# A change to a kernel

A Trainium2 kernel in Tile for eight cores. Each change is traced through the code before it is run; then its result is given, and at the end why.

## The inputs

From the reference program:

~~~python
kernel_name = 'mk_decoder_postln_d1_seqx_r8_ac1edb'
~~~

The reference program's inputs, by name, type and shape, before any split over the cores:

~~~text
x: bfloat16 [32, 128, 128]
ctx_1024: bfloat16 [32, 128, 128]
L0_attn_Wq: bfloat16 [128, 1024]
L0_attn_Wk: bfloat16 [128, 1024]
L0_attn_Wv: bfloat16 [128, 1024]
L0_attn_Wo: bfloat16 [1024, 128]
L0_attn_betas: bfloat16 [1, 16, 1, 64]
L0_xattn_Wq: bfloat16 [128, 128]
L0_xattn_Wk: bfloat16 [128, 128]
L0_xattn_Wv: bfloat16 [128, 128]
L0_ffn_Wg: bfloat16 [128, 8]
L0_ffn_bg: bfloat16 [8]
L0_ffn_W1: bfloat16 [8, 128, 512]
L0_ffn_b1: bfloat16 [8, 512]
L0_ffn_W2: bfloat16 [8, 512, 128]
L0_ffn_b2: bfloat16 [8, 128]
~~~

## The kernel

This version passes the check below.

~~~python
import numpy as np
import concourse.bass as bass
from concourse import mybir
F32 = mybir.dt.float32
BF = mybir.dt.bfloat16
FH = mybir.dt.float16
ALU = mybir.AluOpType
ACTF = mybir.ActivationFunctionType
AX = mybir.AxisListType
PSB = {"ps0": 3, "ps1": 4}
FILL = 0
def input_shard_spec():
    return {
        "x": (("core_a", "core_b", "hbm"), None, None),
        "ctx_1024": (("core_a", "core_b", "hbm"), None, None),
    }
def _tables():
    pos = np.arange(128.0)
    sv = (np.arange(0, 128, 2) + 0.4 * 128) / (1.4 * 128)
    sc = sv[None, :] ** (pos / 512.0)[:, None]
    fr = 1.0 / 10000.0 ** (np.arange(64) / 64.0)
    si, co = np.sin(pos[:, None] * fr), np.cos(pos[:, None] * fr)
    dup = lambda t: np.repeat(t, 2, axis=-1).T
    d = pos[None, :] - pos[:, None]
    dec = np.where(d >= 0, 0.96875 ** np.maximum(d, 0), 0.0)
    perm = np.concatenate([np.arange(0, 128, 2), np.arange(1, 128, 2)])
    return np.concatenate(
        [np.eye(128), dup(co * sc)[:, perm], dup(si * sc)[:, perm], dup(co / sc), dup(si / sc), dec[:, perm], np.eye(128) - 1.0 / 128], axis=1
    ).astype(np.float32)
def kernel(tc, ins, outs):
    nc = tc.nc
    V, A, G, PE, SP = nc.vector, nc.scalar, nc.gpsimd, nc.tensor, nc.sync
    out = outs[0]
    x, ctx = ins["x"], ins["ctx_1024"]
    tabs = nc.inline_tensor(_tables())
    vscr = nc.dram_tensor("vscr", [4, 128, 1024], FH)
    pools = [tc.sbuf_pool(name="const", bufs=1), tc.sbuf_pool(name="work", bufs=2), tc.psum_pool(name="ps", bufs=4)]
    with pools[0] as cp, pools[1] as wp, pools[2] as pp:
        def ct(shape, dt, name):
            return cp.tile(shape, dt, name=name, tag=name)
        cur = [0]
        lastpe = [None]
        def wt(shape, dt, name, bufs=1):
            name = "%s_%d" % (name, cur[0])
            return wp.tile(shape, dt, name=name, tag=name, bufs=bufs)
        def mm(*a, **k):
            lastpe[0] = PE.matmul(*a, **k)
            return lastpe[0]
        def ps(shape, dt=F32, which=None):
            t = "ps%d" % (cur[0] if which is None else which)
            return pp.tile(shape, dt, name=t, tag=t, bufs=PSB[t])
        bank = pp.tile([128, 512], F32, name="bank", tag="bank", bufs=1)
        x_sb = ct([128, 4, 128], BF, "x_sb")
        SP.dma_start(out=x_sb[:], in_=x.rearrange("b t d -> t b d"))
        wk = ct([128, 1024], BF, "wk")
        A.dma_start(out=wk[:], in_=ins["L0_attn_Wk"][:, :])
        wq = ct([128, 1024], BF, "wq")
        SP.dma_start(out=wq[:], in_=ins["L0_attn_Wq"][:, :])
        wv = ct([128, 1024], BF, "wv")
        A.dma_start(out=wv[:], in_=ins["L0_attn_Wv"][:, :])
        betr = ct([128, 8, 64], BF, "betr")
        betT = ct([128, 16], BF, "betT")
        bview = ins["L0_attn_betas"][:, :, :, :].rearrange("a (h f) b v -> f (a b h) v", f=2)
        for f in range(2):
            SP.dma_start(out=betr[64 * f:64 * f + 64], in_=bview[f].unsqueeze(0).to_broadcast([64, 8, 64]))
        for c in range(2):
            SP.dma_start(out=betT[64 * c:64 * c + 64, :], in_=ins["L0_attn_betas"][:, :, :, :].rearrange("a h b v -> v (a b h)"))
        idb = ct([128, 128], BF, "idb")
        G.memset(idb[:], 1.0)
        G.affine_select(out=idb[:], in_=idb[:], pattern=[[-1, 128]], compare_op=ALU.is_equal, fill=0.0, base=0, channel_multiplier=1)
        sel = ct([128, 2], FH, "sel")
        G.memset(sel[:], 0.0)
        G.memset(sel[0:64, 0:1], 1.0)
        G.memset(sel[64:128, 1:2], 1.0)
        mhalf = ct([128, 2], F32, "mhalf")
        G.memset(mhalf[:], -0.5)
        io8 = ct([128, 8], F32, "io8")
        G.iota(io8[:], pattern=[[-1, 8]], base=8, channel_multiplier=0, allow_small_or_imprecise_dtypes=True)
        b2p = ct([128, 128], BF, "b2p")
        G.memset(b2p[:], 0.0)
        mk = [ct([128, 2, 128], BF, "mk%d" % e) for e in range(2)]
        for e in range(2):
            G.memset(mk[e][:], 0.0)
            G.memset(mk[e][:, :, 8:9], 1.0)
        x2h = [ct([128, 2, 128], BF, "x2h%d" % e) for e in range(2)]
        for e in range(2):
            G.memset(x2h[e][:, :, 0:1], 1.0)
        wz = ct([128, 256], BF, "wz")
        V.memset(wz[:], 0.0)
        def fill(n):
            for k in range(n):
                mm(bank[:, 256:512], lhsT=wz[:, 0:128], rhs=wz[:], start=True, stop=True)
        fill(10)
        warm = ct([128, 1], F32, "warm")
        A.activation(out=warm[:], in_=mhalf[:, 0:1], func=ACTF.Exp)
        xT = ct([128, 4, 128], BF, "xT")
        p = ps([128, 4, 128], BF)
        for b in range(4):
            PE.transpose(p[:, b, :], x_sb[:, b, :], idb[:])
        V.tensor_copy(out=xT[:], in_=p[:])
        V2 = [ct([128, 2, 16, 64], FH, "V2%d" % e) for e in range(2)]
        Vs = [ct([128, 2, 16, 64], FH, "Vs%d" % e) for e in range(2)]
        omg = ct([128, 8, 64], FH, "omg")
        gT = ct([128, 16], F32, "gT")
        L = {}
        def late_loads():
            L["ctx"] = ct([128, 4, 128], BF, "ctx_sb")
            SP.dma_start(out=L["ctx"][:], in_=ctx.rearrange("b t d -> t b d"))
            xw = L["xw"] = ct([128, 3, 128], BF, "xw")
            for i, n in enumerate(["Wq", "Wk", "Wv"]):
                SP.dma_start(out=xw[:, i, :], in_=ins["L0_xattn_" + n][:, :])
            tb = L["tb"] = ct([128, 7, 128], F32, "tb")
            SP.dma_start(out=tb[:], in_=tabs[:, :].rearrange("p (i n) -> p i n", i=7))
            wo = L["wo"] = ct([128, 16, 128], BF, "wo")
            for c in range(2):
                SP.dma_start(out=wo[64 * c:64 * c + 64, :, :], in_=ins["L0_attn_Wo"][:, :].rearrange("(j v) d -> v j d", v=64))
            wg = L["wg"] = ct([128, 8], BF, "wg")
            SP.dma_start(out=wg[:], in_=ins["L0_ffn_Wg"][:, :])
            bgb = L["bgb"] = ct([128, 8], BF, "bgb")
            SP.dma_start(out=bgb[:], in_=ins["L0_ffn_bg"][:].partition_broadcast(128))
            SP.dma_start(out=b2p[0:8, :], in_=ins["L0_ffn_b2"][:, :])
        def late_loads2():
            w1b = L["w1b"] = ct([128, 8, 512], BF, "w1b")
            SP.dma_start(out=w1b[:], in_=ins["L0_ffn_W1"][:, 0, :].unsqueeze(0).to_broadcast([128, 8, 512]))
            w1 = L["w1"] = ct([128, 8, 512], BF, "w1")
            SP.dma_start(out=w1[:], in_=ins["L0_ffn_W1"][:, :, :].rearrange("e d h -> d e h"))
            w2 = L["w2"] = ct([128, 8, 4, 128], BF, "w2")
            for e8 in range(8):
                SP.dma_start(out=w2[:, e8], in_=ins["L0_ffn_W2"][e8].rearrange("(c p) d -> p c d", p=128))
        def wprep():
            for q in range(8):
                G.tensor_tensor(out=L["w1"][:, q], in0=L["w1"][:, q], in1=L["w1b"][:, q], op=ALU.subtract)
            SP.dma_start(out=L["w1"][0:1], in_=ins["L0_ffn_b1"][:, :].unsqueeze(0))
        def gates():
            A.activation(out=gT[:], in_=betT[:], func=ACTF.Tanh, scale=0.5)
            A.activation(out=omg[:], in_=betr[:], func=ACTF.Tanh, scale=0.5)
            V.tensor_scalar(out=gT[:], in0=gT[:], scalar1=0.5, scalar2=0.5, op0=ALU.mult, op1=ALU.add)
            V.tensor_scalar(out=omg[:], in0=omg[:], scalar1=-0.5, scalar2=0.5, op0=ALU.mult, op1=ALU.add)
        def vproj(e):
            for c in range(2):
                b = 2 * c + e
                vsb = wt([128, 1024], FH, "vsb%d" % c)
                for hf in range(2):
                    pvv = ps([128, 512])
                    mm(pvv[:], lhsT=xT[:, b, :], rhs=wv[:, hf * 512:(hf + 1) * 512], start=True, stop=True)
                    A.copy(out=vsb[:, hf * 512:(hf + 1) * 512], in_=pvv[:])
                SP.dma_start(out=vscr[b], in_=vsb[:])
                L["vload"] = SP.dma_start(out=V2[e][:, c], in_=vscr[b].rearrange("t f -> (t f)").rearrange("(u p v) -> p u v", p=128, v=64))
                yield
        def vscale(e):
            for c in range(2):
                for n in range(2):
                    L["vs"] = G.tensor_tensor(out=Vs[e][:, c, n * 8:n * 8 + 8], in0=V2[e][:, c, n * 8:n * 8 + 8], in1=omg[:], op=ALU.mult)
        def xkv():
            xw, tb = L["xw"], L["tb"]
            cT = ct([128, 4, 128], BF, "cT")
            p = ps([128, 4, 128], BF)
            for b in range(4):
                PE.transpose(p[:, b, :], L["ctx"][:, b, :], idb[:])
            A.copy(out=cT[:], in_=p[:])
            yield
            wqr = ct([128, 2, 128], F32, "wqr")
            G.tensor_copy(out=wqr[:, 0, :], in_=xw[:, 0, :])
            wkr = ct([128, 128], BF, "wkr")
            for src, dst in ((xw[:, 0, :], wqr[:, 1, :]), (xw[:, 1, :], wkr[:])):
                s2 = src.rearrange("p (i two) -> p i two", two=2)
                d2 = dst.rearrange("p (i two) -> p i two", two=2)
                G.tensor_scalar(out=d2[:, :, 0], in0=s2[:, :, 1], scalar1=-1.0, scalar2=None, op0=ALU.mult)
                G.tensor_copy(out=d2[:, :, 1], in_=s2[:, :, 0])
            wqf = L["wqf"] = ct([128, 2, 128], F32, "wqf")
            pw = ps([128, 256])
            mm(pw[:], lhsT=tb[:, 6, :], rhs=wqr[:].rearrange("p i d -> p (i d)"), start=True, stop=True)
            A.copy(out=wqf[:].rearrange("p i d -> p (i d)"), in_=pw[:])
            wgf = L["wgf"] = ct([128, 8], F32, "wgf")
            G.tensor_copy(out=wgf[:], in_=L["wg"][:])
            bgf = L["bgf"] = ct([128, 8], F32, "bgf")
            G.tensor_copy(out=bgf[:], in_=L["bgb"][:])
            yield
            khT = L["khT"] = ct([128, 4, 128], F32, "khT")
            cf = cT[:].rearrange("p b t -> p (b t)")
            pks = wt([128, 2, 4, 128], F32, "pks")
            for i, w in enumerate((xw[:, 1, :], wkr[:])):
                pk = ps([128, 512])
                mm(pk[:], lhsT=w, rhs=cf, start=True, stop=True)
                A.copy(out=pks[:, i].rearrange("p b t -> p (b t)"), in_=pk[:])
            yield
            tmpk = wt([128, 4, 128], F32, "tmpk")
            G.tensor_tensor(out=khT[:], in0=pks[:, 0], in1=tb[:, 3, :].unsqueeze(1).to_broadcast([128, 4, 128]), op=ALU.mult)
            G.tensor_tensor(out=tmpk[:], in0=pks[:, 1], in1=tb[:, 4, :].unsqueeze(1).to_broadcast([128, 4, 128]), op=ALU.mult)
            G.tensor_tensor(out=khT[:], in0=khT[:], in1=tmpk[:], op=ALU.add)
            vh = L["vh"] = ct([128, 4, 128], F32, "vh")
            pv = ps([128, 4, 128])
            for b in range(4):
                mm(pv[:, b, :], lhsT=cT[:, b, :], rhs=xw[:, 2, :], start=True, stop=True)
            A.copy(out=vh[:], in_=pv[:])
            yield
        fl = lambda t: t[:].rearrange("p t j -> p (t j)")
        S = [dict(), dict()]
        marks = []
        def unit(t, c, u, f):
            o = u * 128 + f * 64
            return t[64 * c:64 * c + 64, o:o + 64]
        def a_proj(e):
            d = S[e]
            T = d["T"] = {}
            d["sk"] = wt([128, 2048], FH, "sk")
            d["sq"] = wt([128, 2048], FH, "sq")
            E = {}
            for nm, W in (("q", wq), ("k", wk)):
                T[nm] = wt([128, 128, 16], FH, nm + "T")
                for g in range(4):
                    p = ps([128, 4, 128])
                    for jj in range(4):
                        j = g * 4 + jj
                        for c in range(2):
                            mm(p[64 * c:64 * c + 64, jj, :], lhsT=W[:, j * 64:(j + 1) * 64], rhs=xT[:, 2 * c + e, :], start=True, stop=True)
                    o = T[nm][:, :, g * 4:(g + 1) * 4].rearrange("p t j -> p j t")
                    if g != 2:
                        d["lastE"] = A.copy(out=o, in_=p[:])
                    else:
                        d["lastT"] = V.tensor_copy(out=o, in_=p[:])
                    if g % 2:
                        yield
            yield from a_elu(e, "q", d["sq"])
        def a_elu(e, nm, dst):
            d = S[e]
            E = wt([128, 2048], BF, nm + "e")
            t = fl(d["T"][nm])
            for o in range(0, 2048, 1024):
                os_ = slice(o, o + 1024)
                A.activation(out=E[:, os_], in_=t[:, os_], func=ACTF.Exp)
                V.tensor_scalar(out=dst[:, os_], in0=t[:, os_], scalar1=0.0, scalar2=None, op0=ALU.max)
                V.tensor_scalar(out=E[:, os_], in0=E[:, os_], scalar1=1.0, scalar2=None, op0=ALU.min)
                add = G if nm == "k" else V
                add.tensor_tensor(out=dst[:, os_], in0=E[:, os_], in1=dst[:, os_], op=ALU.add)
                if nm == "k":
                    s3 = dst[:, os_].rearrange("p (u s) -> p u s", s=64)
                    G.tensor_tensor(out=s3[:, :, 0:32], in0=s3[:, :, 0:32], in1=s3[:, :, 32:64], op=ALU.add)
                yield
        def a_zc(e):
            d = S[e]
            s3 = d["sk"][:].rearrange("p (u s) -> p u s", s=64)
            t1 = s3
            V.tensor_tensor(out=t1[:, :, 0:16], in0=t1[:, :, 0:16], in1=t1[:, :, 16:32], op=ALU.add)
            zc = wt([128, 2, 16], F32, "zc")
            V.tensor_reduce(out=zc[:].rearrange("p n h -> p (n h)"), in_=t1[:, :, 0:16], op=ALU.add, axis=AX.X)
            V.tensor_tensor(out=zc[:, 1, :], in0=zc[:, 0, :], in1=zc[:, 1, :], op=ALU.add)
            V.reciprocal(out=zc[:], in_=zc[:])
            rz = d["rz"] = wt([128, 16, 2], F32, "rz")
            V.tensor_tensor(out=rz[:].rearrange("p (n h) f -> p n (h f)", n=2), in0=zc[:], in1=gT[:].unsqueeze(1).to_broadcast([128, 2, 16]), op=ALU.mult)
        def a_sqn(e, n):
            d = S[e]
            sq = d["sq"]
            if n == 0:
                d["sqn"] = wt([128, 2048], FH, "sqn")
                d["A0"] = wt([128, 2, 16, 64], FH, "A0")
                d["A1"] = wt([128, 2, 8, 64], FH, "A1")
            sqn = d["sqn"]
            pz = ps([128, 8, 2])
            for h in range(8):
                u = n * 8 + h
                for f in range(2):
                    mm(pz[64 * f:64 * f + 64, h, :], lhsT=sq[:, u * 128 + f * 64:u * 128 + f * 64 + 64], rhs=sel[:], start=True, stop=True)
            rsb = wt([128, 8, 2], BF, "rsqb%d" % n)
            with nc.allow_low_precision(reason="rounded once, as a copy would"):
                V.reciprocal(out=rsb[:], in_=pz[:])
            yield
            for hh in range(2):
                p = ps([128, 4, 128])
                for h in range(4):
                    for c in range(2):
                        mm(p[64 * c:64 * c + 64, h, :], lhsT=rsb[:, hh * 4 + h, c:c + 1].to_broadcast([128, 64]), rhs=idb[:], start=True, stop=True)
                o = n * 1024 + hh * 512
                rb = p[:].rearrange("p h s -> p (h s)")
                if e == 1:
                    rb = wt([128, 512], FH, "rb%d" % hh)[:]
                    A.copy(out=rb, in_=p[:].rearrange("p h s -> p (h s)"))
                V.tensor_tensor(out=sqn[:, o:o + 512], in0=sq[:, o:o + 512], in1=rb, op=ALU.mult)
                yield
        def a_lin(e, n):
            d = S[e]
            sq, sqn = d["sq"], d["sqn"]
            for k in range(n + 1):
                p = [ps([128, 8, 64]) for c in range(2)]
                for h in range(8):
                    for c in range(2):
                        for f in range(2):
                            mm(p[c][64 * f:64 * f + 64, h, :], lhsT=unit(sq, c, (n - k) * 8 + h, f), rhs=unit(sqn, c, n * 8 + h, f), start=True, stop=True)
                for c in range(2):
                    A.copy(out=d["A1"][:, c] if k else d["A0"][:, c, n * 8:n * 8 + 8], in_=p[c][:])
                yield
        def a_exp(e, n):
            d = S[e]
            qf, kf = fl(d["T"]["q"]), fl(d["T"]["k"])
            if n == 0:
                d["P"] = [[wt([128, 8, 64], FH, "P%d%d" % (c, m)) for m in range(2)] for c in range(2)]
            nms = []
            p = [ps([128, 8, 64]) for c in range(2)]
            for h in range(8):
                for c in range(2):
                    for f in range(2):
                        mm(p[c][64 * f:64 * f + 64, h, :], lhsT=unit(qf, c, n * 8 + h, f), rhs=unit(kf, c, n * 8 + h, f), start=True, stop=True)
            for c in range(2):
                nm = wt([128, 8], BF, "nm%d%d" % (c, n))
                V.tensor_reduce(out=nm[:], in_=p[c][:], op=ALU.max, axis=AX.X, negate=True)
                nms.append(nm)
            yield
            p2 = [ps([128, 8, 64]) for c in range(2)]
            for h in range(8):
                for c in range(2):
                    for f in range(2):
                        mm(p2[c][64 * f:64 * f + 64, h, :], lhsT=unit(kf, c, n * 8 + h, f), rhs=unit(qf, c, n * 8 + h, f), start=(h == 0), stop=False, skip_group_check=True)
            for c in range(2):
                for h in range(8):
                    for f in range(2):
                        mm(p2[c][64 * f:64 * f + 64, h, :], lhsT=nms[c][:, h:h + 1].to_broadcast([128, 64]), rhs=idb[:, 64 * f:64 * f + 64], start=False, stop=True, skip_group_check=True)
                d["lastexp"] = A.activation(out=d["P"][c][n][:], in_=p2[c][:], func=ACTF.Exp, scale=0.125)
            yield
        def a_norm(e, n):
            d = S[e]
            pz = ps([128, 8, 2])
            for c in range(2):
                for h in range(8):
                    mm(pz[64 * c:64 * c + 64, h, :], lhsT=d["P"][c][n][:, h, :], rhs=sel[:], start=True, stop=True)
            rzs = wt([128, 8, 2], FH, "rzs%d" % n)
            with nc.allow_low_precision(reason="rounded once, as a copy would"):
                V.reciprocal(out=rzs[:], in_=pz[:])
            yield
            for c in range(2):
                p = ps([128, 8, 64])
                for h in range(8):
                    for f in range(2):
                        mm(p[64 * f:64 * f + 64, h, :], lhsT=rzs[:, h, f:f + 1].to_broadcast([128, 64]), rhs=idb[:, 64 * c:64 * c + 64], start=True, stop=True)
                rb = p[:]
                if e == 1:
                    rb = wt([128, 8, 64], FH, "rp%d" % c)[:]
                    A.copy(out=rb, in_=p[:])
                V.tensor_tensor(out=d["P"][c][n][:], in0=d["P"][c][n][:], in1=rb, op=ALU.mult)
                yield
        def a_out(e, n):
            d = S[e]
            P, A0, A1 = d["P"], d["A0"], d["A1"]
            if n == 0:
                d["soft"] = wt([128, 16, 128], FH, "qe")
                d["lin"] = wt([128, 16, 128], FH, "ke")
            def ov(t, f):
                return t[:].rearrange("p j (n u f l) -> p n f u l j", n=2, f=2, l=4)[:, n, f]
            def sp4(t):
                return t[:].rearrange("p u (l j) -> p u l j", l=4)
            def fs(f):
                return slice(64 * f, 64 * f + 64)
            pn = [ps([128, 8, 64]) for f in range(2)]
            for h in range(8):
                for f in range(2):
                    for c in range(2):
                        mm(pn[f][64 * c:64 * c + 64, h, :], lhsT=Vs[e][fs(f), c, n * 8 + h, :], rhs=P[c][n][fs(f), h, :], start=True, stop=True)
            for f in range(2):
                A.copy(out=ov(d["soft"], f), in_=sp4(pn[f]))
            yield
            pl = [ps([128, 8, 64]) for f in range(2)]
            for h in range(8):
                for k in range(n, -1, -1):
                    for f in range(2):
                        for c in range(2):
                            mm(pl[f][64 * c:64 * c + 64, h, :], lhsT=V2[e][fs(f), c, (n - k) * 8 + h, :], rhs=A1[fs(f), c, h, :] if k else A0[fs(f), c, n * 8 + h, :], start=(k == n), stop=(k == 0))
            for f in range(2):
                V.tensor_tensor(out=ov(d["lin"], f), in0=sp4(pl[f]), in1=d["rz"][:, n * 8:n * 8 + 8, f].unsqueeze(2).unsqueeze(3).to_broadcast([128, 8, 4, 16]), op=ALU.mult)
            yield
        def a_wo(e):
            d = S[e]
            rT = d["rT"] = wt([128, 2, 2, 64], F32, "rT")
            po = [ps([128, 128]) for c in range(2)]
            for i, t in enumerate((d["soft"], d["lin"])):
                for j in range(16):
                    for c in range(2):
                        mm(po[c][:], lhsT=L["wo"][64 * c:64 * c + 64, j, :], rhs=t[64 * c:64 * c + 64, j, :], start=(j == 0 and i == 0), stop=(j == 15 and i == 1))
            for c in range(2):
                V.tensor_tensor(out=rT[:, :, c, :], in0=po[c][:].rearrange("p (q i) -> p i q", i=2), in1=xT[:, 2 * c + e, :].rearrange("p (q i) -> p i q", i=2), op=ALU.add)
            yield
        def stats(src, pfx):
            ag = wt([128, 2, 2], F32, pfx + "ag")
            for c in range(2):
                st = wt([128, 6], F32, pfx + "st%d" % c)
                V.bn_stats(out=st[:], in_=src[:, c, :])
                V.bn_aggr(out=ag[:, c, :], in_=st[:])
            rs = wt([128, 2], F32, pfx + "rs")
            V.tensor_scalar(out=rs[:], in0=ag[:, :, 1], scalar1=1e-5, scalar2=None, op0=ALU.add)
            i = G.tensor_tensor(out=rs[:], in0=rs[:], in1=mhalf[:], op=ALU.pow)
            return ag, rs, i
        def norm(dst, src, ag, rs, c, lo=0):
            V.tensor_scalar(out=dst[:, c, lo:], in0=src[:, c, lo:], scalar1=ag[:, c, 0:1], scalar2=rs[:, c:c + 1], op0=ALU.subtract, op1=ALU.mult)
        def anorm(dst, src, ag, rs, cs, name):
            nb = wt([128, 2], F32, name)
            V.scalar_tensor_tensor(out=nb[:], in0=ag[:, :, 0], scalar=-1.0, in1=rs[:], op0=ALU.mult, op1=ALU.mult)
            for c in cs:
                A.activation(out=dst[:, c, :], in_=src[:, c, :], func=ACTF.Identity, scale=rs[:, c:c + 1], bias=nb[:, c:c + 1])
        def f_xattn(e):
            d = S[e]
            tb, rT = L["tb"], d["rT"]
            idf = tb[:, 0, :]
            def tab(k):
                return tb[:, k, :].rearrange("p (i q) -> p i q", i=2).unsqueeze(2).to_broadcast([128, 2, 2, 64])
            def v4(t):
                return t.rearrange("p (i c q) -> p i c q", i=2, c=2)
            pq = ps([128, 2, 256])
            for i in range(2):
                mm(pq[:, i, :], lhsT=L["wqf"][:, i, :], rhs=rT[:].rearrange("p i c q -> p (i c q)"), start=True, stop=True)
            qh = wt([128, 2, 2, 64], F32, "qh")
            tq = wt([128, 2, 2, 64], F32, "tq")
            V.tensor_tensor(out=qh[:], in0=v4(pq[:, 0, :]), in1=tab(1), op=ALU.mult)
            V.tensor_tensor(out=tq[:], in0=v4(pq[:, 1, :]), in1=tab(2), op=ALU.mult)
            yield
            pc = ps([128, 2, 2, 64])
            for c in range(2):
                for i, q in enumerate((qh, tq)):
                    mm(pc[:, c], lhsT=L["khT"][:, 2 * c + e, :], rhs=q[:, :, c, :], start=(i == 0), stop=(i == 1))
            scT = wt([128, 2, 2, 64], F32, "scT")
            V.tensor_tensor(out=scT[:], in0=pc[:].rearrange("p c i q -> p i c q"), in1=tab(5), op=ALU.mult)
            yield
            pr = ps([128, 2, 128])
            for i in range(2):
                PE.transpose(pr[:, i, :], rT[:, i].rearrange("p c q -> p (c q)"), idf)
            ag, rs, _ = stats(pr, "a")
            x1 = wt([128, 2, 128], F32, "x1")
            for i in range(2):
                norm(x1, pr, ag, rs, i)
            px = ps([128, 2, 128])
            for i in range(2):
                for c in range(2):
                    mm(px[64 * c:64 * c + 64, i, :], lhsT=scT[:, i, c, :], rhs=L["vh"][:, 2 * c + e, :], start=True, stop=True)
            t = wt([128, 2, 128], F32, "res")
            for i in range(2):
                V.scalar_tensor_tensor(out=t[:, i, :], in0=px[:, i, :], scalar=rs[:, i:i + 1], in1=x1[:, i, :], op0=ALU.mult, op1=ALU.add)
            yield
            ag, rs, d["lnpow"] = stats(t, "b")
            x2 = d["x2"] = ct([128, 2, 128], F32, "x2%d" % e)
            for c in range(2):
                norm(x2h[e], t, ag, rs, c, 1)
            p = ps([128, 2, 128], BF)
            for c in range(2):
                PE.transpose(p[:, c, :], x2h[e][:, c, :], idb[:])
            x2b = d["x2b"] = ct([128, 256], BF, "x2b%d" % e)
            V.tensor_copy(out=x2b[:], in_=p[:].rearrange("p c t -> p (c t)"))
            anorm(x2, t, ag, rs, (0, 1), "nb")
            yield
        def f_gate(e):
            d = S[e]
            x2 = d["x2"]
            pt = ps([128, 2, 128])
            for c in range(2):
                PE.transpose(pt[:, c, :], x2[:, c, :], L["tb"][:, 0, :])
            x2f = wt([128, 2, 128], F32, "x2f")
            A.copy(out=x2f[:], in_=pt[:])
            yield
            pg = ps([128, 2, 8])
            for c in range(2):
                mm(pg[:, c, :], lhsT=x2f[:, c, :], rhs=L["wgf"][:], start=True, stop=True)
            lg = d["lg"] = wt([128, 2, 8], F32, "lg")
            V.tensor_tensor(out=lg[:], in0=pg[:], in1=L["bgf"][:].unsqueeze(1).to_broadcast([128, 2, 8]), op=ALU.add)
            lm = wt([128, 2], F32, "lm")
            V.tensor_reduce(out=lm[:], in_=lg[:], op=ALU.max, axis=AX.X)
            V.tensor_tensor(out=lg[:], in0=lg[:], in1=lm[:].unsqueeze(2).to_broadcast([128, 2, 8]), op=ALU.subtract)
            eq = wt([128, 2, 8], F32, "eq")
            V.scalar_tensor_tensor(out=eq[:], in0=lg[:], scalar=0.0, in1=io8[:].unsqueeze(1).to_broadcast([128, 2, 8]), op0=ALU.is_ge, op1=ALU.mult)
            em = wt([128, 2], F32, "em")
            V.tensor_reduce(out=em[:], in_=eq[:], op=ALU.max, axis=AX.X)
            mf = d["mf"] = ct([128, 2, 8], F32, "mf%d" % e)
            V.tensor_tensor(out=mf[:], in0=eq[:], in1=em[:].unsqueeze(2).to_broadcast([128, 2, 8]), op=ALU.is_equal)
            yield
            V.tensor_copy(out=mk[e][:, :, 0:8], in_=mf[:])
            pm = ps([128, 2, 128])
            for c in range(2):
                mm(pm[:, c, :], lhsT=mk[e][:, c, :], rhs=idb[:], start=True, stop=True)
            M9 = ct([128, 256], BF, "M9%d" % e)
            A.copy(out=M9[:], in_=pm[:].rearrange("p c t -> p (c t)"))
            yield
            pb = ps([128, 2, 128])
            for c in range(2):
                mm(pb[:, c, :], lhsT=M9[:, c * 128:(c + 1) * 128], rhs=b2p[:], start=True, stop=True)
            acc = d["acc"] = ct([128, 2, 128], F32, "acc%d" % e)
            f_gw(e)
            for c in range(2):
                V.scalar_tensor_tensor(out=acc[:, c, :], in0=pb[:, c, :], scalar=d["wgt"][:, c:c + 1], in1=x2[:, c, :], op0=ALU.mult, op1=ALU.add)
            V.tensor_tensor(out=mf[:], in0=mf[:], in1=d["wgt"][:].unsqueeze(2).to_broadcast([128, 2, 8]), op=ALU.mult)
            yield
        def f_gw(e):
            d = S[e]
            t = wt([128, 2, 8], F32, "gt")
            A.activation(out=t[:], in_=d["lg"][:], func=ACTF.Tanh, scale=0.5)
            den = wt([128, 2, 8], F32, "gden")
            V.tensor_scalar(out=den[:], in0=t[:], scalar1=-1.0, scalar2=1.0, op0=ALU.mult, op1=ALU.add)
            V.reciprocal(out=den[:], in_=den[:])
            V.scalar_tensor_tensor(out=t[:], in0=t[:], scalar=1.0, in1=den[:], op0=ALU.add, op1=ALU.mult)
            wgt = d["wgt"] = ct([128, 2], F32, "wgt%d" % e)
            V.tensor_reduce(out=wgt[:], in_=t[:], op=ALU.add, axis=AX.X)
            V.reciprocal(out=wgt[:], in_=wgt[:])
        def f_ffn(e, experts):
            d = S[e]
            k = 0
            for e8 in experts:
                hs = wt([128, 4, 256], BF, "hs", bufs=2)
                w = e if e == 0 else e8 % 2
                for i in range(2):
                    ph = ps([128, 2, 256], which=w)
                    for ch in range(2):
                        mm(ph[:, ch, :], lhsT=L["w1"][:, e8, (2 * i + ch) * 128:(2 * i + ch + 1) * 128], rhs=d["x2b"][:], start=True, stop=True)
                    A.activation(out=hs[:, 2 * i:2 * i + 2, :], in_=ph[:], func=ACTF.Silu)
                yield
                py = ps([128, 2, 128], which=w)
                for ch in range(4):
                    for c in range(2):
                        mm(py[:, c, :], lhsT=hs[:, ch, c * 128:(c + 1) * 128], rhs=L["w2"][:, e8, ch, :], start=(ch == 0 and c == 0), stop=(ch == 3), skip_group_check=True)
                for c in range(2):
                    V.scalar_tensor_tensor(out=d["acc"][:, c, :], in0=py[:, c, :], scalar=d["mf"][:, c, e8:e8 + 1], in1=d["acc"][:, c, :], op0=ALU.mult, op1=ALU.add)
            yield
        def f_half(i):
            d = S[1]
            for e8 in range(8):
                hs = wt([128, 4, 128], BF, "hh", bufs=3)
                ph = ps([128, 4, 128], which=e8 % 2)
                for ch in range(4):
                    mm(ph[:, ch, :], lhsT=L["w1"][:, e8, ch * 128:(ch + 1) * 128], rhs=d["x2b"][:, i * 128:(i + 1) * 128], start=True, stop=True)
                A.activation(out=hs[:], in_=ph[:], func=ACTF.Silu)
                py = ps([128, 128], which=e8 % 2)
                for ch in range(4):
                    mm(py[:], lhsT=hs[:, ch, :], rhs=L["w2"][:, e8, ch, :], start=(ch == 0), stop=(ch == 3))
                V.scalar_tensor_tensor(out=d["acc"][:, i, :], in0=py[:], scalar=d["mf"][:, i, e8:e8 + 1], in1=d["acc"][:, i, :], op0=ALU.mult, op1=ALU.add)
                yield
            t = d["acc"][:, i, :]
            st, ag, rs = (ct([128, k], F32, "%s%d" % (n, i)) for n, k in (("hst", 6), ("hag", 2), ("hrs", 1)))
            V.bn_stats(out=st[:], in_=t)
            V.bn_aggr(out=ag[:], in_=st[:])
            V.tensor_scalar(out=rs[:], in0=ag[:, 1:2], scalar1=1e-5, scalar2=None, op0=ALU.add)
            G.tensor_tensor(out=rs[:], in0=rs[:], in1=mhalf[:, 0:1], op=ALU.pow)
            mine = ct([128, 128], BF, "half%d" % i)
            V.tensor_scalar(out=mine[:], in0=t, scalar1=ag[:, 0:1], scalar2=rs[:], op0=ALU.subtract, op1=ALU.mult)
            every = ct([128, 8, 128], BF, "ehalf%d" % i)
            with tc.collective(replica_groups=[list(range(8))], shared_outs=[every[:]], sems=1) as cc:
                (recv,) = cc.sems
                cc.remote_dma_broadcast_einops(every[:], mine[:], remote_sem=recv, repeat="R p f -> S p R f")
                cc.wait_inc(recv, 16, acquire=[every[:]])
            ov = out.rearrange("(r c e) (q i) d -> e i c q r d", c=2, e=2, i=2)[1, i]
            for c in range(2):
                SP.dma_start(out=ov[c], in_=every[64 * c:64 * c + 64])
            yield
        def f_end(e):
            d = S[e]
            t = d["acc"]
            mine = ct([128, 2, 128], BF, "mine%d" % e)
            ag, rs, _ = stats(t, "c")
            anorm(mine, t, ag, rs, (1,), "nc")
            norm(mine, t, ag, rs, 0)
            every = ct([128, 8, 256], BF, "every%d" % e)
            with tc.collective(replica_groups=[list(range(8))], shared_outs=[every[:]], sems=1) as cc:
                (recv,) = cc.sems
                cc.remote_dma_broadcast_einops(every[:], mine[:].rearrange("p c d -> p (c d)"), remote_sem=recv, repeat="R p f -> S p R f")
                cc.wait_inc(recv, 16, acquire=[every[:]])
            ov = out.rearrange("(r c e) (q i) d -> e c q r (i d)", c=2, e=2, i=2)[e]
            for c in range(2):
                SP.dma_start(out=ov[c], in_=every[64 * c:64 * c + 64])
            yield
        def chain(*gs):
            for g in gs:
                if g is not None:
                    yield from g
        def once(fn, *a):
            fn(*a)
            yield
        def zip_(*gs):
            gs = list(gs)
            while gs:
                for g in list(gs):
                    cur[0] = g[0]
                    try:
                        next(g[1])
                    except StopIteration:
                        gs.remove(g)
        def run(e, *gs):
            zip_(*[(e, g) for g in gs])
        run(0, a_proj(0))
        run(1, vproj(0))
        late_loads()
        late_loads2()
        gates()
        run(1, xkv())
        run(0, chain(a_exp(0, 0), a_exp(0, 1)), a_sqn(0, 0))
        zip_((0, chain(a_norm(0, 0), a_norm(0, 1))), (0, chain(a_sqn(0, 1), a_lin(0, 0), a_lin(0, 1))), (1, a_proj(1)))
        run(0, chain(a_elu(0, "k", S[0]["sk"]), once(a_zc, 0)), once(vscale, 0))
        vs0 = L["vs"]
        zip_((0, chain(a_out(0, 0), a_out(0, 1), a_wo(0))), (1, vproj(1)))
        run(0, chain(f_xattn(0), f_gate(0)))
        run(1, chain(a_exp(1, 0), a_exp(1, 1), a_norm(1, 0), a_norm(1, 1)), chain(a_sqn(1, 0), a_sqn(1, 1), a_lin(1, 0), a_lin(1, 1)))
        run(1, chain(a_elu(1, "k", S[1]["sk"]), once(a_zc, 1)))
        run(1, once(vscale, 1))
        run(1, once(wprep))
        run(1, chain(a_out(1, 0), a_out(1, 1), a_wo(1)))
        run(1, f_xattn(1))
        run(0, f_ffn(0, range(8)))
        run(0, f_end(0))
        run(1, f_gate(1))
        run(1, f_half(0))
        run(1, f_half(1))
        for k in range(FILL):
            mm(bank[:, 256:384], lhsT=wz[:, 0:128], rhs=wz[:, 0:128], start=True, stop=True)
~~~

## The check

Each version is built for the chip and then run in the instruction-level simulator with its race detector on. The run must end, and the outputs must be finite and agree with the reference within bounds. A version can fail by a data race, a semaphore race, a deadlock, NaN or inf, wrong values, a read of memory that it has not written, or a refusal by the build. The simulator fills memory that was never written with NaN and refuses most reads of bytes that still belong to an earlier tile. Tile gives a tile its slot at its first write; tiles of one tag take their slots in the order in which the code first writes them, while other ready work may be reordered; a deadlock over slots is found when the kernel is built.

## Change 1, to the kernel above

~~~diff
--- before.py
+++ after.py
@@ -7,8 +7,8 @@
 ALU = mybir.AluOpType
 ACTF = mybir.ActivationFunctionType
 AX = mybir.AxisListType
-PSB = {"ps0": 3, "ps1": 4}
-FILL = 0
+PSB = {"ps0": 4, "ps1": 3}
+FILL = 127
 def input_shard_spec():
     return {
         "x": (("core_a", "core_b", "hbm"), None, None),
@@ -27,8 +27,72 @@
     return np.concatenate(
         [np.eye(128), dup(co * sc)[:, perm], dup(si * sc)[:, perm], dup(co / sc), dup(si / sc), dec[:, perm], np.eye(128) - 1.0 / 128], axis=1
     ).astype(np.float32)
+ORDER = {
+    "PE": [
+        (26, 40), (2202, 2210), (42, 85), (122, 122), (87, 112), (124, 128), (184, 215), (2211, 2214), (218, 233), (2215, 2216), (235, 266),
+        (284, 308), (267, 282), (130, 168), (310, 341), (172, 174), (344, 351), (179, 182), (353, 384), (419, 434), (402, 417), (385, 400),
+        (436, 451), (471, 486), (453, 469), (488, 495), (515, 539), (559, 574), (497, 513), (541, 548), (576, 607), (550, 557), (628, 643),
+        (610, 617), (645, 698), (619, 626), (791, 793), (2217, 2220), (831, 831), (700, 715), (833, 833), (716, 731), (1068, 1117), (2221, 2226),
+        (757, 788), (2227, 2231), (1119, 1150), (797, 828), (1168, 1183), (837, 868), (1151, 1166), (1185, 1192), (2232, 2233), (871, 1000),
+        (1195, 1236), (1003, 1004), (1239, 1320), (1007, 1013), (1322, 1346), (1022, 1025), (1349, 1392), (2234, 2237), (1395, 1495), (2238, 2248),
+        (1498, 1529), (2249, 2249), (1532, 1547), (1036, 1037), (1578, 1609), (2250, 2250), (1042, 1043), (2251, 2256), (1612, 1643), (1045, 1046),
+        (2257, 2264), (1646, 1677), (2265, 2274), (1680, 1743), (1054, 1058), (1851, 1855), (1746, 1809), (1857, 1871), (1812, 1813), (1873, 1887),
+        (1816, 1819), (1889, 1903), (1821, 1834), (1905, 1919), (2275, 2289), (1921, 1951), (2290, 2296), (1845, 1846), (1994, 1995), (2297, 2301),
+        (1953, 1960), (1997, 1998), (1963, 1967), (2302, 2316), (1969, 1976), (2006, 2007), (2020, 2023), (2009, 2010), (2030, 2033), (2025, 2028),
+        (2040, 2043), (2317, 2318), (2035, 2038), (2050, 2053), (2045, 2048), (2060, 2063), (2319, 2320), (2055, 2058), (2070, 2073), (2065, 2068),
+        (2080, 2083), (2075, 2078), (2090, 2093), (2321, 2324), (2085, 2088), (2111, 2114), (2095, 2098), (2121, 2124), (2116, 2119), (2131, 2134),
+        (2126, 2129), (2141, 2144), (2325, 2328), (2136, 2139), (2151, 2154), (2146, 2149), (2161, 2164), (2156, 2159), (2171, 2174), (2166, 2169),
+        (2181, 2184), (2176, 2179), (2186, 2189),
+    ],
+    "Activation": [
+        (36, 95), (114, 114), (113, 113), (118, 118), (129, 129), (123, 123), (747, 747), (125, 125), (283, 283), (131, 131), (162, 169), (300, 300),
+        (173, 175), (155, 155), (738, 738), (418, 418), (401, 401), (154, 154), (183, 183), (470, 470), (461, 461), (514, 549), (608, 608),
+        (558, 558), (679, 679), (609, 627), (794, 794), (792, 792), (832, 834), (678, 678), (677, 677), (733, 733), (732, 732), (789, 790),
+        (1555, 1555), (870, 870), (869, 869), (734, 734), (1193, 1193), (1184, 1184), (1167, 1167), (1550, 1550), (1237, 1365), (1393, 1393),
+        (1375, 1375), (1428, 1428), (1427, 1427), (1479, 1496), (1478, 1478), (1530, 1531), (1040, 1041), (1548, 1548), (1611, 1611), (1044, 1044),
+        (1610, 1610), (1679, 1679), (1059, 1059), (1678, 1678), (1056, 1056), (1853, 1936), (1849, 1850), (1952, 1952), (1949, 1949), (1996, 1996),
+        (1965, 1968), (2011, 2011), (2008, 2008), (2024, 2074), (1986, 1986), (2084, 2185),
+    ],
+    "DVE": [
+        (25, 68), (115, 115), (104, 104), (119, 119), (116, 117), (216, 234), (120, 120), (748, 748), (121, 121), (309, 309), (749, 749), (739, 739),
+        (343, 343), (342, 342), (352, 352), (157, 157), (435, 435), (740, 740), (452, 487), (156, 156), (496, 496), (531, 575), (505, 505),
+        (680, 680), (644, 644), (618, 618), (735, 735), (681, 681), (699, 699), (1551, 1551), (752, 752), (682, 682), (753, 753), (1556, 1556),
+        (754, 754), (1101, 1101), (755, 755), (1118, 1118), (756, 756), (1100, 1100), (830, 830), (829, 829), (1557, 1557), (935, 936), (1194, 1194),
+        (736, 737), (1002, 1002), (1001, 1001), (1228, 1228), (1552, 1552), (1227, 1227), (1238, 1238), (1005, 1006), (1321, 1321), (1011, 1014),
+        (1338, 1338), (1015, 1018), (1348, 1366), (1020, 1020), (1394, 1394), (1376, 1376), (1445, 1445), (1026, 1026), (1021, 1021), (1028, 1028),
+        (1027, 1027), (1029, 1032), (1497, 1497), (1034, 1034), (1039, 1039), (1035, 1035), (1560, 1560), (1038, 1038), (1561, 1561), (1549, 1549),
+        (1562, 1564), (1047, 1047), (1645, 1645), (1048, 1048), (1644, 1644), (1049, 1052), (1060, 1060), (1053, 1053), (1061, 1064), (1745, 1745),
+        (1067, 1067), (1744, 1744), (1065, 1066), (1811, 1811), (1810, 1810), (1865, 1866), (1814, 1815), (1881, 1882), (1820, 1820), (1897, 1898),
+        (1823, 1823), (1825, 1825), (1824, 1824), (1826, 1827), (1913, 1914), (1829, 1829), (1835, 1835), (1830, 1830), (1837, 1837), (1836, 1836),
+        (1838, 1839), (1929, 1929), (1840, 1840), (1930, 1930), (1841, 1841), (1848, 1848), (1844, 1844), (1945, 1945), (1843, 1843), (1946, 1946),
+        (1847, 1847), (1961, 1961), (1999, 1999), (1962, 1962), (2000, 2004), (2012, 2012), (2005, 2005), (2013, 2015), (1977, 1977), (2016, 2016),
+        (1978, 1978), (2019, 2019), (1981, 1981), (2017, 2017), (1982, 1982), (2018, 2018), (2029, 2029), (1979, 1979), (2039, 2039), (1980, 1980),
+        (1983, 1983), (2049, 2049), (1987, 1987), (2059, 2059), (1985, 1985), (2069, 2101), (2120, 2120), (2102, 2102), (2130, 2130), (2104, 2104),
+        (2140, 2195),
+    ],
+    "Pool": [
+        (18, 18), (16, 17), (13, 13), (21, 21), (15, 15), (24, 24), (14, 14), (22, 23), (19, 19), (11, 11), (20, 20), (12, 12), (164, 165),
+        (167, 167), (163, 163), (166, 166), (170, 171), (750, 750), (176, 176), (751, 751), (744, 744), (741, 741), (745, 746), (742, 743),
+        (1574, 1574), (177, 177), (1572, 1572), (178, 178), (1573, 1573), (1558, 1558), (1571, 1571), (1559, 1565), (1575, 1575), (1567, 1567),
+        (1566, 1566), (1576, 1576), (1019, 1019), (1553, 1553), (1569, 1569), (1033, 1033), (1554, 1554), (1570, 1570), (1568, 1568), (1828, 2194),
+    ],
+    "SP": [
+        (3, 10), (134, 143), (126, 126), (132, 132), (127, 127), (133, 133), (144, 795), (835, 835), (796, 796), (836, 1577),
+    ],
+}
+OTHER = ("DMACopy", "TilePoolBoundary", "RemoteDMABroadcastHostgenTriggerAnt", "RegisterAlu", "ISA")
+def _issue_order(tc, first):
+    traced = list(tc.nc.cur_bb.bb.instructions)[first:]
+    info = mybir.DependencyInfo(mybir.DependencyClass.NoSync, mybir.DependencyReason.DATA)
+    for name, runs in ORDER.items():
+        own = [(k, i) for k, i in enumerate(traced) if str(i.engine).split(".")[-1] == name and (str(i.opcode).split(".")[-1] not in OTHER or (name == "SP" and "DMACopy" in str(i.opcode)))]
+        seq = [i for a, b in runs for k, i in own if a <= k <= b]
+        assert name == "SP" or len(seq) == len(own) == len({i.name for i in seq})
+        for a, b in zip(seq, seq[1:]):
+            tc.add_manual_dep(b, a.name, info, reason="issue order")
 def kernel(tc, ins, outs):
     nc = tc.nc
+    first = len(nc.cur_bb.bb.instructions)
     V, A, G, PE, SP = nc.vector, nc.scalar, nc.gpsimd, nc.tensor, nc.sync
     out = outs[0]
     x, ctx = ins["x"], ins["ctx_1024"]
@@ -602,3 +666,4 @@
         run(1, f_half(1))
         for k in range(FILL):
             mm(bank[:, 256:384], lhsT=wz[:, 0:128], rhs=wz[:, 0:128], start=True, stop=True)
+        _issue_order(tc, first)
~~~

### Trace

1. The hunks, in order.
- `PSB` goes from ps0 3, ps1 4 to ps0 4, ps1 3. `FILL` goes from 0 to 127 matmuls on `bank[:, 256:384]`.
- `ORDER`, `OTHER` and `_issue_order` are new. Each pair of neighbours in a listed engine sequence gets a NoSync edge.
- `first` is taken before the pools. `_issue_order(tc, first)` is called after the fills.

2. PSUM space: 4 + 3 + 1 (`bank`) = 8 banks of 2 KiB, and the Trainium skill's PSUM page gives 8 per partition. It fits exactly, as 3 + 4 + 1 did.

3. Do the indices match the trace? Three pool boundaries take 0-2, and x_sb, wk, wq, wv, betr and betT take 3-10. The Pool setup is 11-24, the `wz` memset 25, `fill(10)` 26-35, `warm` 36, the transposes 37-40 and the xT copy 41. `a_proj(0)` is 42-113, its elu 114-121 and `vproj(0)` 122-133. Onward, `a_exp(0,0)` starts at 184, `f_xattn(0)` at 1003, `a_exp(1,0)` at 1068, `f_ffn(0)` at 1851, `f_half(0)` at 2020 and `f_half(1)` at 2111. The last DVE instruction is 2195, and with four collective instructions and two DMAs the fills start at 2202. 2202 + 126 = 2328, the last PE index listed. The length assertion fits these counts.

4. Fills: they read `wz`, written at 25, and write `bank`, first written at 26. All writers are TensorE, which the TensorE page says starts and completes matmuls in program order. Nobody reads `bank`. An edge from 42 back to 2202 points at a later-traced instruction, but the fill depends only on 25 and earlier fills, so no cycle arises.

5. Does any reordering oppose a data dependency?
- Pool runs 13, then 15, then 14: zero first, then the ones. It runs 11 before 12, and 750 before 751.
- 747-749 run before 738-740: these are separate halves of `sk`, `ke`.
- A runs 129 before 123: `vsb1` and `vsb0` are distinct tags.
- DVE runs 1067 before 1065: both read `wgt`, made at 1064, and mk was copied at 1053 before mf is scaled. 2005 stands before 2019 likewise.
- DVE runs 1981, 1982, 1979, 1980, 1983: each bn_stats precedes its bn_aggr.
- PE runs 284-299 before 267-282: different banks, each after its `start=(h == 0)` matmuls in 235-266. A start clears bits only in its own bank, so nothing is cleared across.
None is opposed.

6. Slots in ps1, now three. First trips: 122, 124 and 128 fill three banks. 130 comes after 267-282 on PE, and A runs 129, 123, 747, 125, 283, 131. 283 needs only 267-282, already ahead of 130. No circle.

7. ps1 next: 453 and 462 beside 179, whose A183 stands after 418 and 401. PE has issued 402-417 and 385-400 before 453, so A183 is reachable. 497, 506 and 541 then need 183, 470 and 461, all ahead. The vproj tiles 791, 793, 831 are three; 833 needs A794, which precedes A834.

8. ps0 at the tight spot: 645 opens two tiles whose copies 678, 677 come after A834, which needs PE 833, which stands after 700-715. Live are 645a, 645b, 683 and 700; the tile opened at 702 needs V699. DVE reaches 699 after 644, 618, 735 and 681, which need A679 and PE 628-643 and 610-617; 699 itself needs PE 683-698. So a fourth slot is returned. With three slots this would stick, but `PSB` gives ps0 four.

9. ps1 in the second group: 1068a, 1068b and 1102 take three. 1119a and b need two of V1101, V1118, V1100; 1185 needs the third. V1101 waits behind 752 and 753, which need Pool 742 and 751, which need V740 and `omg` (157), both earlier. A1193 stands before 1184 and 1167, so 1185 must not need those: the three earlier tiles are all freed by DVE before 830. It closes.

10. Middle: 1349, 1367, 1377 with A 1365, 1393, 1375 need three banks and have them. 1446a, 1446b and 1480 have A 1479, 1496, 1478; 1480 takes the slot left by 1395a, 1395b or 1429, all freed by A1428, A1427, V1445. 1682 needs A1679, whose input 1677 is past. No wait points forward.

11. Cross-engine: V1020 waits on Pool 1019, behind 1565-1576. Those need SP 796 and 836 and the w1 loads, whose sources are A792-834, long issued. V1034 waits on Pool 1033, behind 1553 (V1552, A1550), all earlier. DVE 1038 needs PE 1036-1037, which precede 1578. `w1` row 0 is written by 1577 after 1569-1576, and the expert matmuls at 1851 keep their tracked wait.

12. Last trips: A1849-1850 stand after A1936 and before A1952. PE 1845 needs V1843/1844, placed around V1945, whose matmuls 1937-1944 precede 1845. PE 1994-1995 need A1849-1850, then 1953 needs A1949, ahead of A1996. In `f_half`, 2030 before 2025 lies on different tags, and 2111 (ps0) before 2095 (ps1) keeps per-tag first-write order. `hh` has three buffers with at most one expert running ahead. A1986 waits on V1985 and Pool 1984, which need V1983, after e8=1's 2039. All are reachable.

13. Tag order as a whole: the per-tag first writes checked run upward (ps0: 559, 576, 628, 645, 683, 700; ps1: 1994, 1997, 2006, 2009, 2030). Soft and lin reuse `qe`, `ke` only after the elu readers.

14. Races and collectives: NoSync edges remove no semaphore, and bank sharing stays with Tile's tracking. The collectives' own instructions are left out by `OTHER`, with data edges intact. A critical spot for hidden trouble is how the builder takes edges to later-traced instructions, which the Trainium skill does not say.

15. Forecast: the riskiest access is the tile opened at 702 with all four ps0 banks held; V699 on an unblocked DVE queue frees one. No cycle or overwritten value was found, so a pass is expected, with deadlock the leftover risk.

Verdict before the run: it passes the check (chance of passing: 86 in 100).

### Result

The version passed the check.

## Why change 1 passed

A near version deadlocked:

~~~text
concourse.bass_interp.DeadlockException: Deadlock detected!
Core 0, ins I-144, InstMatmult from kernel.py::111 deadlocked waiting for instruction I-2684, InstMatmult from kernel.py::111 to start in instruction I-144
Core 0, ins I-145, InstMatmult from kernel.py::111 deadlocked waiting for instruction I-144, InstMatmult from kernel.py::111 to start in instruction I-145
Core 0, ins I-153, InstMatmult from kernel.py::111 deadlocked waiting for instruction I-152, InstMatmult from kernels/tile_own_
~~~

From that version to this one (the hunks that bear on the fault; one other is left out):

~~~diff
--- before.py
+++ after.py
@@ -30,18 +30,18 @@
 ORDER = {
     "PE": [
-        (2202, 2203), (26, 40), (2204, 2212), (42, 85), (122, 122), (87, 112), (124, 128), (184, 215), (2213, 2216), (218, 233), (2217, 2218),
-        (235, 266), (284, 308), (267, 282), (130, 168), (310, 341), (172, 174), (344, 351), (179, 182), (353, 384), (419, 434), (402, 417),
-        (385, 400), (436, 451), (471, 486), (453, 469), (488, 495), (515, 539), (559, 574), (497, 513), (541, 548), (576, 607), (550, 557),
-        (628, 643), (610, 617), (645, 698), (619, 626), (791, 793), (2219, 2222), (831, 831), (700, 715), (833, 833), (716, 731), (1068, 1117),
-        (2223, 2228), (757, 788), (2229, 2233), (1119, 1150), (797, 828), (1168, 1183), (837, 868), (1151, 1166), (1185, 1192), (2234, 2235),
-        (871, 1000), (1195, 1236), (1003, 1004), (1239, 1320), (1007, 1013), (1322, 1346), (1022, 1025), (1349, 1392), (2236, 2239), (1395, 1495),
-        (2240, 2250), (1498, 1529), (2251, 2251), (1532, 1547), (1036, 1037), (1578, 1609), (2252, 2252), (1042, 1043), (2253, 2258), (1612, 1643),
-        (1045, 1046), (2259, 2266), (1646, 1677), (2267, 2276), (1680, 1743), (1054, 1058), (1851, 1855), (1746, 1809), (1857, 1871), (1812, 1813),
-        (1873, 1887), (1816, 1819), (1889, 1903), (1821, 1834), (1905, 1919), (2277, 2291), (1921, 1951), (2292, 2298), (1845, 1846), (1994, 1995),
-        (2299, 2303), (1953, 1960), (1997, 1998), (1963, 1967), (2304, 2318), (1969, 1976), (2006, 2007), (2020, 2023), (2009, 2010), (2030, 2033),
-        (2025, 2028), (2040, 2043), (2319, 2320), (2035, 2038), (2050, 2053), (2045, 2048), (2060, 2063), (2321, 2322), (2055, 2058), (2070, 2073),
-        (2065, 2068), (2080, 2083), (2075, 2078), (2090, 2093), (2323, 2326), (2085, 2088), (2111, 2114), (2095, 2098), (2121, 2124), (2116, 2119),
-        (2131, 2134), (2126, 2129), (2141, 2144), (2327, 2330), (2136, 2139), (2151, 2154), (2146, 2149), (2161, 2164), (2156, 2159), (2171, 2174),
-        (2166, 2169), (2181, 2184), (2176, 2179), (2186, 2189),
+        (26, 40), (2202, 2210), (42, 85), (122, 122), (87, 112), (124, 128), (184, 215), (2211, 2214), (218, 233), (2215, 2216), (235, 266),
+        (284, 308), (267, 282), (130, 168), (310, 341), (172, 174), (344, 351), (179, 182), (353, 384), (419, 434), (402, 417), (385, 400),
+        (436, 451), (471, 486), (453, 469), (488, 495), (515, 539), (559, 574), (497, 513), (541, 548), (576, 607), (550, 557), (628, 643),
+        (610, 617), (645, 698), (619, 626), (791, 793), (2217, 2220), (831, 831), (700, 715), (833, 833), (716, 731), (1068, 1117), (2221, 2226),
+        (757, 788), (2227, 2231), (1119, 1150), (797, 828), (1168, 1183), (837, 868), (1151, 1166), (1185, 1192), (2232, 2233), (871, 1000),
+        (1195, 1236), (1003, 1004), (1239, 1320), (1007, 1013), (1322, 1346), (1022, 1025), (1349, 1392), (2234, 2237), (1395, 1495), (2238, 2248),
+        (1498, 1529), (2249, 2249), (1532, 1547), (1036, 1037), (1578, 1609), (2250, 2250), (1042, 1043), (2251, 2256), (1612, 1643), (1045, 1046),
+        (2257, 2264), (1646, 1677), (2265, 2274), (1680, 1743), (1054, 1058), (1851, 1855), (1746, 1809), (1857, 1871), (1812, 1813), (1873, 1887),
+        (1816, 1819), (1889, 1903), (1821, 1834), (1905, 1919), (2275, 2289), (1921, 1951), (2290, 2296), (1845, 1846), (1994, 1995), (2297, 2301),
+        (1953, 1960), (1997, 1998), (1963, 1967), (2302, 2316), (1969, 1976), (2006, 2007), (2020, 2023), (2009, 2010), (2030, 2033), (2025, 2028),
+        (2040, 2043), (2317, 2318), (2035, 2038), (2050, 2053), (2045, 2048), (2060, 2063), (2319, 2320), (2055, 2058), (2070, 2073), (2065, 2068),
+        (2080, 2083), (2075, 2078), (2090, 2093), (2321, 2324), (2085, 2088), (2111, 2114), (2095, 2098), (2121, 2124), (2116, 2119), (2131, 2134),
+        (2126, 2129), (2141, 2144), (2325, 2328), (2136, 2139), (2151, 2154), (2146, 2149), (2161, 2164), (2156, 2159), (2171, 2174), (2166, 2169),
+        (2181, 2184), (2176, 2179), (2186, 2189),
     ],
     "Activation": [
~~~

The easiest place to break was a trailing fill on `bank` moved ahead of the opening fills. `fill(10)` writes `bank[:, 256:512]` at traced indices 26 to 35. The `FILL` loop later writes `bank[:, 256:384]`, inside those columns, so each trailing fill must follow them as write after write. `_issue_order` adds the opposite kind of constraint through `tc.add_manual_dep(b, a.name, ...)`: the later entry waits for the earlier one.

This version's list begins `(26, 40), (2202, 2210), (42, 85)`. All ten opening fills come first, so the manual edges and the write order agree.

The near version began `(2202, 2203), (26, 40)`. Its edges put 2203 before 26, while the overlap puts 26 before both trailing fills, which is a cycle. The message fits: I-144, a matmul from `mm`, waits for the far later-numbered matmul I-2684 to start, and I-145 waits for I-144. I-144 is likely index 26 and I-2684 likely 2203; the message gives no traced indices. The remaining PE entries keep their order with the fill indices lowered by two, in step with `FILL` going from 129 to 127.

The deciding rule comes from the code's overlapping slices and edge direction. The message prints the wait of I-144 on I-2684; the printed part does not name what I-2684 waits for. A version with 127 fills and one of them ahead of 26 was not run.

On a chip. No chip run of this version is shown, and a pass in the simulator leaves that open.

The trace in hindsight. Step 4 decided it: a trailing fill depends on "25 and earlier fills", and the list keeps 26 to 35 ahead of 2202.

Step 4 is false in "An edge from 42 back to 2202": the neighbour before 42 is 2210, and 2202 follows 40. Step 11 is false in "behind 1565-1576": 1569, 1570 and 1568 stand after 1019 in the Pool list.

Step 8's recount holds: 645 opens two tiles, 683 and 700 one each, and V699 frees the slot for 702. That three slots would stick there was not run.

Step 14 left open how the builder takes edges to later-traced instructions. The pass settles that such edges are accepted here where no dependence opposes them.

To carry over. When a hand-written issue order moves later-traced matmuls forward, check that none is listed ahead of an earlier-traced write to overlapping columns of the same tile, even if nobody reads that tile.
